# Graph network: edge-softmax attention layer, then mean-aggregation layer, with residuals

A Trainium2 kernel in raw Bass, and a series of changes to it. Each change is traced through the code, then its result is given.

The kernel walks 49 node tiles of 128 rows: the vector and scalar engines normalise `x`, the tensor engine transposes and projects it, GpSimd forms head products, and the vector engine reduces them while the sync queue stores `ho` and `es_st` to DRAM. Edges, sorted by destination when they arrive out of order, then get attention weights through segmented scans. Two further walks gather source rows through an eight-slot ring and sum them per destination tile with one-hot matmuls in PSUM, once weighted and once as a mean. Each engine runs its own instruction stream, and tile buffers come in pairs indexed by `k`. Inside the walks most hand-overs are waits on a semaphore whose count follows the tile or pair number.

## The inputs

The reference program's inputs, by name, type and shape:

~~~text
x: float32 [6250, 512]
src: int32 [100000]
dst: int32 [100000]
edge_attr_8: float32 [100000, 8]
L0_gnn_W: float32 [512, 512]
L0_gnn_b: float32 [512]
L0_gnn_w_att_src: float32 [8, 64]
L0_gnn_w_att_dst: float32 [8, 64]
L1_gnn_W_self: float32 [512, 512]
L1_gnn_W_neigh: float32 [512, 512]
L1_gnn_bias: float32 [512]
L1_gnn_gamma: float32 [512]
L1_gnn_beta: float32 [512]
~~~

## The kernel

This version passes the check below. Parts that the changes do not touch are left out, as marked.

~~~python
import concourse.bass as bass
from concourse import mybir
from contextlib import ExitStack
F32 = mybir.dt.float32
F32R = mybir.dt.float32r
BF16 = mybir.dt.bfloat16
I32 = mybir.dt.int32
ALU = mybir.AluOpType
ACT = mybir.ActivationFunctionType
AX = mybir.AxisListType
N_NODES, N_EDGES, DIM, HEADS = 6250, 100000, 512, 8
HEAD_DIM = DIM // HEADS
P = 128
KC = DIM // P
NT = -(-N_NODES // P)
LAST_ROWS = N_NODES - (NT - 1) * P
CHUNKS = P // HEADS
TILES = -(-N_EDGES // (P * CHUNKS)) * CHUNKS
TPC = TILES // CHUNKS
CHUNK = TPC * P
PAIRS = TILES // 2
LAST_PAIR = (N_EDGES - 1) // (2 * P)
ROWS = TILES // 8
ROW_EDGES = 8 * P
FULL_ROWS = N_EDGES // ROW_EDGES
REST = N_EDGES - FULL_ROWS * ROW_EDGES
FULL_TILES = N_EDGES // P
BUCKETS = NT + 1
PAD_DST = 8000
BIG = 1e38
EPS = 1e-5
SLOPE = 0.2
RING = 8
WEIGHED, WORK = 5, 3
AHEAD = 2
GW = 2 * DIM
EW = HEADS + 1
COUNT_STEPS, PLACE_STEPS = 8, 17
CODE = 512
def wait(eng, sem, value):
    if not (isinstance(value, int) and value <= 0):
        eng.wait_ge(sem, value)
def ring(buf, u, depth, width):
    return buf[:, bass.ds((u % depth) * width, width)]
def gnn_kernel(nc, x, src, dst, dist, w0t, b0, att_src, att_dst, wst, wnt, bias, gamma, beta, out):
    h_tab = nc.dram_tensor("h_tab", (NT * P, DIM), F32).ap()
    es_tab = nc.dram_tensor("es_tab", (NT * P, HEADS), F32).ap()
    x1_tab = nc.dram_tensor("x1_tab", (NT * P, DIM), F32).ap()
    h1_tab = nc.dram_tensor("h1_tab", (NT * P, DIM), F32).ap()
    dst_tab = nc.dram_tensor("dst_tab", (TILES * P, 1), I32).ap()
    src_tab = nc.dram_tensor("src_tab", (TILES * P, 1), I32).ap()
    dist_tab = nc.dram_tensor("dist_tab", (TILES * P, HEADS), F32).ap()
    ctx = ExitStack()
    with ctx:
        def sb(name, shape, dt=F32):
            return ctx.enter_context(nc.sbuf_tensor(name, shape, dt))
        def sem(name):
            return ctx.enter_context(nc.semaphore(name))
# ... lines 59 to 120 left out
        with nc.sbuf_tensor("edf", [P, 2 * CHUNK], F32) as edf:
            pass
        with nc.sbuf_tensor("msg", [P, WEIGHED * GW], F32) as msg:
# ... lines 124 to 129 left out
        ps = [ctx.enter_context(nc.psum_tensor(f"bank{b}", [P, 512], F32)) for b in range(8)]
# ... lines 131 to 196 left out
        def part_of_coef(first, n):
            return coef[:, first:first + n]
# ... lines 199 to 211 left out
        def disorder(eng):
            eng.wait_ge(o_flag, 1)
            c = eng.value_load(flag[0:1, 0:1], min_val=0, max_val=N_EDGES)
            return eng.snap(c)
        def sort_tiles(eng, body):
            body(0, P)
            with eng.Fori(1, FULL_TILES) as t:
                body(t, P)
            body(FULL_TILES, N_EDGES - FULL_TILES * P)
        def bounds(eng, d):
            c = eng.value_load(code[0:1, bass.ds(d, 1)], min_val=0, max_val=LAST_PAIR * CODE + LAST_PAIR)
            lo = nc.s_assert_within(c // CODE, 0, LAST_PAIR, skip_runtime_bounds_check_because="a count of pairs")
            hi = nc.s_assert_within(c % CODE, 0, LAST_PAIR, skip_runtime_bounds_check_because="a count of pairs")
            return eng.snap(lo), eng.snap(hi)
        def rest_of(eng, lo, hi, body):
            with eng.If(lo < hi):
                with eng.Fori(lo + 1, hi + 1) as u:
                    body(u)
                eng.nop()
            eng.nop()
        def second_then_rest(eng, lo, hi, second, between, body, after=None, end=None, last=None):
            second_pair = nc.s_assert_within(lo + 1, 1, LAST_PAIR, skip_runtime_bounds_check_because="lo < hi")
            def if_second(step):
                with eng.If(lo < hi):
                    step()
                    eng.nop()
                eng.nop()
            if_second(lambda: second(second_pair))
            between()
            if after:
                if_second(lambda: after(second_pair))
            with eng.If(lo + 1 < hi):
                with eng.Fori(lo + 2, hi + 1) as u:
                    body(u)
                eng.nop()
            eng.nop()
            if end:
                end()
            if last:
                if_second(lambda: last(hi))
        def node_tiles(eng, body, peeled=2):
            for d in range(peeled):
                body(d, d % 2)
            with eng.Fori(peeled // 2, NT // 2 - 1) as j:
                body(2 * j, 0)
                body(2 * j + 1, 1)
            for d in range(NT - 3, NT):
                body(d, d % 2)
        def tiles_by_two(eng, body):
            for i in range(4):
                body(i, i % 2, i // 2)
            with eng.Fori(2, NT // 2 - 1) as j:
                body(2 * j, 0, j)
                body(2 * j + 1, 1, j)
            for i in range(NT - 3, NT):
                body(i, i % 2, i // 2)
        def from_tile(d, first):
            return not isinstance(d, int) or d >= first
        def in_tiles(d):
            return not isinstance(d, int) or 0 <= d < NT
        def tile_done(eng, d, lo, done_f, done_b):
            eng.wait_ge(done_f, d)
            eng.wait_ge(done_b, lo + WORK)
        def slot_free(eng, firsts, u, done_f, done_b):
            wait(eng, done_f, firsts)
            wait(eng, done_b, u)
        def load_row(eng, row, of, signal):
            eng.dma_start(row[:, :], of.rearrange("(a n) -> a n", a=1).to_broadcast([P, DIM])).then_inc(signal, 16)
        @block.sync
        def _(sp):
            def edge_rows(part, of, width, signal, skip=0):
                n, rest = FULL_ROWS * ROW_EDGES * width, REST * width - skip
                sp.dma_start(part[0:FULL_ROWS, :],
                             of[skip:n + skip].rearrange("(r e) -> r e", r=FULL_ROWS)).then_inc(signal, 16)
                sp.dma_start(part[FULL_ROWS:FULL_ROWS + 1, 0:rest],
                             of[n + skip:n + skip + rest].rearrange("(r e) -> r e", r=1)).then_inc(signal, 16)
            sp.dma_start(xt[0][:, :], x[0:P, :]).then_inc(x_in[0], 16)
            sp.wait_ge(padded, 5)
            edge_rows(dst_c, dst, 1, o_in)
            edge_rows(dst_next, dst, 1, o_in, skip=1)
            sp.dma_start(xt[1][:, :], x[P:2 * P, :]).then_inc(x_in[1], 16)
            def edge_loads(dst, src, dist):
                edge_rows(src_c, src, 1, s_ec)
# ... lines 295 to 300 left out
            def column(of, t, n):
                return of[bass.ds(t * P, n)].rearrange("(p a) -> p a", a=1)
            def feed_count(t, n):
                sp.wait_ge(c_v[0], COUNT_STEPS * t + 1)
                sp.dma_start(dst_col[0:n, :], column(dst, t, n)).then_inc(c_in[0], 16)
            def feed_place(t, n):
                for q in range(3):
                    wait(sp, c_o[q], 16 * t)
                sp.wait_ge(c_v[1], PLACE_STEPS * t + 1)
                sp.dma_start(dst_col[0:n, :], column(dst, t, n)).then_inc(c_in[1], 16)
                sp.dma_start(src_col[0:n, :], column(src, t, n)).then_inc(c_src, 16)
                sp.dma_start(dist_col[0:n, :], dist[bass.ds(t * P, n), :]).then_inc(c_dist, 16)
            fallen = disorder(sp)
            with sp.If(fallen > 0):
                sp.wait_ge(c_pad, 1)
                sort_tiles(sp, feed_count)
                sp.wait_ge(c_start, 1)
                sort_tiles(sp, feed_place)
                for q in range(3):
                    sp.wait_ge(c_o[q], 16 * (FULL_TILES + 1))
                dst_sorted = dst_tab.rearrange("e a -> (e a)")
                edge_rows(dst_c, dst_sorted, 1, s_ec)
                edge_loads(dst_sorted, src_tab.rearrange("e a -> (e a)"), dist_tab)
            with sp.If(fallen < 1):
                sp.sem_inc(s_ec, 32)
                edge_loads(dst, src, dist)
            sp.nop()
            def store(i, k):
                sp.wait_ge(a_h, i + 1)
                sp.dma_start(h_tab[bass.ds(i * P, P), :], ho[k][:, :]).then_inc(h_out[k], 16)
                sp.wait_ge(a_es, i + 1)
                sp.dma_start(es_tab[bass.ds(i * P, P), :], es_st[k][:, :]).then_inc(es_out[k], 16)
            with sp.Fori(0, NT // 2) as j:
                store(2 * j, 0)
                store(2 * j + 1, 1)
            store(NT - 1, 0)
            sp.wait_ge(e_sg, 1)
            def hand(j, k):
                sp.dma_start(st_i[k][:, :], src_g[:, bass.ds(j * CHUNKS, CHUNKS)]).then_inc(st_in[k], 16)
            def move(j, k, n):
                sp.wait_ge(eg_in[k], 16 * CHUNKS * (n + 1))
                sp.dma_start(es_all[:, bass.ds(j * P, P)], es_r[k][:, :]).then_inc(es_mv[k], 16)
            hand(0, 0)
            hand(1, 1)
            sp.wait_ge(e_ev, 20)
            with sp.Fori(0, TPC // 2 - 1) as j:
                move(2 * j, 0, j)
                hand(2 * j + 2, 0)
                move(2 * j + 1, 1, j)
                hand(2 * j + 3, 1)
            move(TPC - 3, 0, TPC // 2 - 1)
            hand(TPC - 1, 0)
            move(TPC - 2, 1, TPC // 2 - 1)
            move(TPC - 1, 0, TPC // 2)
            with sp.Fori(0, PAIRS // RING) as i:
                for k in range(RING):
                    sp.wait_ge(g_in[k], 32 * (i + 1))
                    sp.sem_inc(in0, 1)
            sp.sem_inc(in0, AHEAD - 1)
            sp.dma_start(ws.rearrange("p (k n) -> p k n", k=KC),
# ... lines 361 to 363 left out
            for row, of in ((row_bias, bias), (row_gamma, gamma), (row_beta, beta)):
                load_row(sp, row, of, s_w1)
            with sp.Fori(0, PAIRS // RING) as i:
                for k in range(RING):
                    sp.wait_ge(g_in[k], 32 * (i + 1) + 32 * (PAIRS // RING))
                    sp.sem_inc(in1, 1)
        @block.gpsimd
        def _(pool):
# ... lines 372 to 381 left out
            def place(t, n):
# ... lines 383 to 386 left out
                for q, (tab, col) in enumerate(((dst_tab, dst_col), (src_tab, src_col), (dist_tab, dist_col))):
                    pool.indirect_dma_start(tab, bass.IndirectOffsetOnAxis(ap=place_i, axis=0), col,
                                            None).then_inc(c_o[q], 16)
            with pool.If(disorder(pool) > 0):
                sort_tiles(pool, place)
            pool.nop()
            pool.wait_ge(s_row, 48)
            def products(i, k, n):
                pool.wait_ge(a_h, i + 1)
                wait(pool, a_es, i - 1)
                pool.tensor_tensor(ms[k][:, :], ho[k][:, :], row_as[:, :], ALU.mult).then_inc(a_ms, 1)
                wait(pool, a_ed, i - 1)
                pool.tensor_tensor(md[k][:, :], ho[k][:, :], row_ad[:, :], ALU.mult).then_inc(a_md, 1)
            tiles_by_two(pool, products)
            for k in range(2):
                pool.wait_ge(es_out[k], 16 * ((NT + 1 - k) // 2))
# ... lines 403 to 411 left out
            group(1, 0)
            with pool.Fori(1, TPC // 2) as j:
                group(0, j)
                group(1, j)
            group(0, TPC // 2)
            def gathers(table, landed, idx_ready, used):
                def pair(i, m):
# ... lines 419 to 426 left out
                        ).then_inc(landed[k], 16)
                for m in range(RING):
                    pair(0, m)
                with pool.Fori(1, PAIRS // RING) as i:
                    for m in range(RING):
                        pair(i, m)
            for k in range(2):
                pool.wait_ge(h_out[k], 16 * ((NT + 1 - k) // 2))
            gathers(h_tab, g_in, idx0, msg0)
            for k in range(2):
                pool.wait_ge(h1_out[k], 16 * ((NT + 1 - k) // 2))
            gathers(h1_tab, g_in, idx1, lo1)
        @block.scalar
        def _(act):
            def normalise(i, k, n):
                act.wait_ge(a_mv, i + 1)
                act.activation(sd[k][:, :], mv[k][:, 1:2], ACT.Sqrt, bias=eps_c[:, :]).then_inc(a_sd, 1)
                act.wait_ge(a_nm, i + 1)
                wait(act, a_tr, i - 1)
                act.activation(hn[k][:, :], xt[k][:, :], ACT.Relu, bias=nm[k][:, :],
                               scale=rs[k][:, :]).then_inc(a_h0, 1)
                act.wait_ge(a_tr, i + 1)
                wait(act, a_mm, i - 1)
                act.copy(hT[k][:, :], ps[k][:, :]).then_inc(a_hT, 1)
                if in_tiles(i + 2):
                    rows = LAST_ROWS if isinstance(i, int) and i + 2 == NT - 1 else P
                    act.wait_ge(a_h0, i + 1)
                    act.dma_start(xt[k][0:rows, :], x[bass.ds((i + 2) * P, rows), :]).then_inc(x_in[k], 16)
            act.dma_start(w0[:, :].rearrange("p (k n) -> p k n", k=KC),
                         w0t.rearrange("(k p) n -> p k n", p=P)).then_inc(s_w, 16)
            for row, of in ((row_b0, b0), (row_as, att_src), (row_ad, att_dst)):
                load_row(act, row, of, s_row)
            act.wait_ge(k_cf, 1)
            tiles_by_two(act, normalise)
            def step_d(d, u):
                s = d + u
                act.wait_ge(d_tr, s + 2)
                act.wait_ge(d_mm, s + 1)
                act.copy(ohT_b[:, :], ps[2][:, 0:P].bitcast(BF16)).then_inc(d_cp, 1)
            def tile_d(d, k):
                lo, hi = bounds(act, d)
                step_d(d, lo)
                rest_of(act, lo, hi, lambda u: step_d(d, u))
            act.wait_ge(b_code, 1)
            node_tiles(act, tile_d)
            e_by_group = ex3[:, :, 0:HEADS].rearrange("p (c j) h -> p j c h", j=TPC)
            es_by_group = es_all.rearrange("p (j c h) -> p j c h", c=CHUNKS, h=HEADS)
            act.wait_ge(e_same, 3)
            for g in range(0, TPC, 4):
                m = min(4, TPC - g)
                act.wait_ge(t_x, g // 4 + 1)
                act.copy(e_by_group[:, g:g + m], es_by_group[:, g:g + m])
                act.wait_ge(t_tr, g // 4 + 1)
                act.copy(scan[:, g * P:(g + m) * P], ps[g // 4 % 2][:, 0:m * P]).then_inc(t_cp, 1)
            def stage(u, ready):
                act.copy(idx_ring[:, bass.ds((u % RING) * 2, 2)], src_e[:, bass.ds(2 * u, 2)]).then_inc(ready, 1)
            act.wait_ge(t_v, 22)
            for u in range(RING):
                stage(u, idx0)
            for k in range(2):
                act.dma_start(xt[k][:, :], x[k * P:(k + 1) * P, :]).then_inc(xl[k], 16)
            for g in range(0, TPC, 4):
                act.wait_ge(t_z, g // 4 + 1)
                some = e_by_group[:, g:min(g + 4, TPC)]
                act.activation(some, some, ACT.Exp).then_inc(t_ex, 1)
            def new_pair0(u):
                act.wait_ge(in0, u + 1)
                stage(u + RING, idx0)
            def normalise0(d, k):
                act.wait_ge(f_rr, d + 1)
                wait(act, x1_out[k], 8 * (d - k))
                act.copy(rdeg[:, bass.ds(d, 1)], rr[k][:, HEADS:EW])
                for h in range(HEADS):
                    cols = slice(h * HEAD_DIM, (h + 1) * HEAD_DIM)
                    last = act.activation(hn[k][:, cols], ps[k][:, cols], ACT.Copy, scale=rr[k][:, h:h + 1])
                last.then_inc(f_w, 1)
            def sqrt0(d, k):
                act.wait_ge(f_mv, d + 1)
                act.activation(sd[k][:, :], mv[k][:, 1:2], ACT.Sqrt, bias=eps_c[:, :]).then_inc(f_sd, 1)
                act.dma_start(x1_tab[bass.ds(d * P, P), :], hn[k][:, :]).then_inc(x1_out[k], 16)
            def normed0(d, k):
                act.wait_ge(f_nm, d + 1)
                wait(act, h1_out[k], 8 * (d - k))
                act.activation(ho[k][:, :], hn[k][:, :], ACT.Relu, bias=nm[k][:, :],
                               scale=rs[k][:, :]).then_inc(f_h1, 1)
                act.wait_ge(f_h1, d + 1)
                act.dma_start(h1_tab[bass.ds(d * P, P), :], ho[k][:, :]).then_inc(h1_out[k], 16)
            def tile0(d, k):
                lo, hi = bounds(act, d)
# ... lines 516 to 519 left out
                if from_tile(d, 2):
                    sqrt0(d - 2, k)
                    n = LAST_ROWS if isinstance(d, int) and d == NT - 1 else P
                    act.dma_start(xt[k][0:n, :], x[bass.ds(d * P, n), :]).then_inc(xl[k], 16)
                rest_of(act, lo, hi, lambda u: new_pair0(u + 1))
            new_pair0(0)
# ... lines 526 to 540 left out
            def load_tile(d, k):
                act.dma_start(ho[k][:, :], h1_tab[bass.ds(d * P, P), :]).then_inc(hl[k], 16)
            def load_x1(d, k):
                act.dma_start(xt[k][:, :], x1_tab[bass.ds(d * P, P), :]).then_inc(x1l[k], 16)
            def split(u):
                act.wait_ge(in1, u + 1)
                act.activation(ring(hi_r, u, WORK, GW), ring(g_ring, u, RING, GW), ACT.Copy).then_inc(hi1, 1)
                stage(u + RING, idx1)
            def new_pair1(d, u):
                slot_free(act, d + 1, u, done_f1, done_b1)
                split(u)
            def transposed1(d, k):
                act.wait_ge(m_htr, d + 1)
                wait(act, m_self, d - 1)
                act.copy(hT[k][:, :], ps[4][:, :]).then_inc(m_hT, 1)
                act.wait_ge(m_mtr, d + 1)
                wait(act, m_y, d - 1)
                act.copy(mT[k][:, :], ps[5][:, :]).then_inc(m_mT, 1)
            def mean1(d, k, lo):
                tile_done(act, d + 1, lo, done_f1, done_b1)
                wait(act, m_mtr, d - 1)
                act.activation(hn[k][:, :], ps[k][:, :], ACT.Copy, scale=rdeg[:, bass.ds(d, 1)]).then_inc(m_mn, 1)
            def sqrt1(d, k):
                act.wait_ge(n_mv, d + 1)
                act.activation(sd[k][:, :], mv[k][:, 1:2], ACT.Sqrt, bias=eps_c[:, :]).then_inc(n_sd, 1)
            def normalise1(d, k):
                act.wait_ge(n_nm, d + 1)
                wait(act, y_out[k], 8 * (d - k))
                act.activation(yo[k][:, :], ps[6 + k][:, :], ACT.Identity, bias=nm[k][:, :],
                               scale=rs[k][:, :]).then_inc(n_yn, 1)
            def store1(d, k, n=P):
                act.wait_ge(n_o, d + 1)
                act.dma_start(out[bass.ds(d * P, n), :], yo[k][0:n, :]).then_inc(y_out[k], 16)
            def load_h1(d, k):
                act.dma_start(ho[k][:, :], h1_tab[bass.ds(d * P, P), :]).then_inc(hl[k], 16)
            def load_x1(d, k):
                act.dma_start(xt[k][:, :], x1_tab[bass.ds(d * P, P), :]).then_inc(x1l[k], 16)
            def between1(d, k, lo):
                if in_tiles(d - 4):
# ... lines 580 to 591 left out
            def tile1(d, k):
                lo, hi = bounds(act, d)
                between1(d, k, lo)
                rest_of(act, lo, hi, lambda u: new_pair1(d, u + 1))
# ... lines 596 to 600 left out
            for d in range(NT, NT + 4):
                between1(d, d % 2, LAST_PAIR)
            store1(NT - 1, 0, LAST_ROWS)
            for k in range(2):
                act.wait_ge(y_out[k], 16 * ((NT + 1 - k) // 2))
            act.wait_ge(s_w1, 80)
        @block.tensor
        def _(pe):
# ... lines 609 to 612 left out
            def count(t, n):
                pe.wait_ge(c_v[0], COUNT_STEPS * t + 7)
                mm(ps[0][:, 0:BUCKETS], lo_hot, hi_hot, start=True, stop=True).then_inc(c_pe[0], 1)
            def look_up(t, n):
                pe.wait_ge(c_v[1], PLACE_STEPS * t + 8)
                mm(ps[0][:, 0:BUCKETS], lo_hot, hi_hot, start=True, stop=True)
                mm(ps[3][:, 0:P], ones_m, diag, start=True, stop=True)
                pe.transpose(ps[1][:, 0:P], lo_hot, ident[:, :]).then_inc(c_pe[1], 1)
                pe.wait_ge(c_v[1], PLACE_STEPS * t + 9)
                mm(ps[2][:, 0:BUCKETS], lo_hotT, table, start=True, stop=True).then_inc(c_pe[1], 1)
            with pe.If(disorder(pe) > 0):
                sort_tiles(pe, count)
                pe.wait_ge(c_v[0], COUNT_STEPS * (FULL_TILES + 1))
# ... lines 626 to 640 left out
            def transpose_in(i, k):
                pe.wait_ge(a_h0, i + 1)
                wait(pe, a_hT, i - 1)
                for c in range(KC):
                    last = pe.transpose(ps[k][:, c * P:(c + 1) * P], hn[k][:, c * P:(c + 1) * P], ident[:, :])
                last.then_inc(a_tr, 1)
            def project(i, k, n):
                if in_tiles(i + 1):
                    transpose_in(i + 1, 1 - k)
                pe.wait_ge(a_hT, i + 1)
# ... lines 651 to 655 left out
            transpose_in(0, 0)
            tiles_by_two(pe, project)
            pe.wait_ge(s_dist, 32)
            for b in range(8):
# ... lines 660 to 670 left out
            pe.sem_inc(d_tr, 1)
            pe.sem_inc(d_mm, 1)
            pe.wait_ge(d_split, 5)
            def step_d(d, u):
                s = d + u
                pe.wait_ge(d_oh, s + 1)
                pe.wait_ge(d_cp, s + 1)
                for i in range(2):
                    last = pe.transpose(ps[2][:, i * P // 2:(i + 1) * P // 2].bitcast(BF16),
                                        oh_b[:, i * P:(i + 1) * P], ident_b[:, :])
                last.then_inc(d_tr, 1)
                pe.wait_ge(d_cp, s + 2)
                pe.wait_ge(d_red, s + 1)
                for i in range(2):
                    last = mm(ps[3][:, i * 3 * HEADS:(i + 1) * 3 * HEADS], ohT_b[:, i * P:(i + 1) * P],
                              ed3[:, bass.ds(d * 3 * HEADS, 3 * HEADS)], start=True, stop=True)
                last.then_inc(d_mm, 1)
            def tile_d(d, k):
                lo, hi = bounds(pe, d)
                step_d(d, lo)
                rest_of(pe, lo, hi, lambda u: step_d(d, u))
            pe.wait_ge(b_code, 1)
            pe.sem_inc(d_cp, 1)
            node_tiles(pe, tile_d)
            for g in range(0, TPC, 4):
                pe.wait_ge(t_x, g // 4 + 1)
                wait(pe, t_cp, g // 4 - 1)
                for j in range(g, min(g + 4, TPC)):
                    last = pe.transpose(ps[g // 4 % 2][:, (j - g) * P:(j - g + 1) * P], es_all[:, j * P:(j + 1) * P],
                                        ident[:, :])
                last.then_inc(t_tr, 1)
            pe.wait_ge(t_v, 5)
            for q in range(4):
                last = pe.transpose(ps[2][0:1, q * P:(q + 1) * P], ends[:, q:q + 1], ident[:, :])
            last.then_inc(t_pe, 1)
            pe.wait_ge(t_v, 19)
            for q in range(2):
                last = pe.transpose(ps[3][:, q:q + 1], inits[q][0:1, :], ident[0:1, 0:1])
            last.then_inc(t_pe, 1)
            pe.wait_ge(t_v, 22)
            for g in range(0, TPC, 4):
                wait(pe, t_z, g // 4 - 1)
                for j in range(g, min(g + 4, TPC)):
                    last = pe.transpose(ps[g // 4 % 2][:, (j - g) * P:(j - g + 1) * P], scan[:, j * P:(j + 1) * P],
                                        ident[:, :])
                last.then_inc(t_bt, 1)
            pe.sem_inc(done_a0, 1)
            pe.sem_inc(done_b0, WORK)
            pe.wait_ge(t_co, -(-TPC // 4))
            def add0(k, one_hot, u, t, start):
                mm(ps[k][:, :], one_hot[:, :], msg[:, bass.ds((u % WEIGHED) * GW + t * DIM, DIM)],
                   start=start, stop=True, skip_group_check=True)
                return mm(ps[2 + k][:, 0:EW], one_hot[:, :], ex_buf[:, bass.ds((2 * u + t) * EW, EW)],
                          start=start, stop=True, skip_group_check=True)
            def first0(d, u, k):
                pe.wait_ge(msg0, u + 1)
                pe.wait_ge(hot_f0, d + 1)
                add0(k, oh_first[0], u, 0, True)
                add0(k, oh_first[1], u, 1, False).then_inc(done_f0, 1)
            def step0(u, k):
                pe.wait_ge(msg0, u + 1)
                pe.wait_ge(hot_a0, u)
                add0(k, oh_rest[0], u, 0, False).then_inc(done_a0, 1)
                pe.wait_ge(hot_b0, u)
                add0(k, oh_rest[1], u, 1, False).then_inc(done_b0, 1)
            def tile0(d, k):
                lo, hi = bounds(pe, d)
                wait(pe, f_w, d - 1)
                first0(d, lo, k)
                rest_of(pe, lo, hi, lambda u: step0(u, k))
# ... lines 741 to 745 left out
            def add1(k, one_hot, u, t, start):
                for part in (hi_r, lo_r):
                    last = mm(ps[k][:, :], one_hot[:, :], part[:, bass.ds((u % WORK) * GW + t * DIM, DIM)],
                              start=start and part is hi_r, stop=True, skip_group_check=True)
                return last
            def first1(d, u, k):
                pe.wait_ge(lo1, u + 1)
                pe.wait_ge(hot_f1, d + 1)
                add1(k, ohr_first[0], u, 0, True)
                add1(k, ohr_first[1], u, 1, False).then_inc(done_f1, 1)
            def step1(u, k):
                pe.wait_ge(lo1, u + 1)
                pe.wait_ge(hot_a1, u)
                add1(k, ohr_rest[0], u, 0, False).then_inc(done_a1, 1)
                pe.wait_ge(hot_b1, u)
                add1(k, ohr_rest[1], u, 1, False).then_inc(done_b1, 1)
# ... lines 762 to 780 left out
            def neighbours1(d, k):
                pe.wait_ge(m_mT, d + 1)
                for c in range(KC):
                    last = mm(ps[6 + k][:, :], mT[k][:, c * P:(c + 1) * P], wn[:, c * DIM:(c + 1) * DIM],
                              start=False, stop=(c == KC - 1))
                last.then_inc(m_y, 1)
# ... lines 787 to 792 left out
                def between():
                    if in_tiles(d - 2):
                        neighbours1(d - 2, k)
                    if in_tiles(d - 1):
                        transpose1(d - 1, 1 - k)
# ... lines 798 to 805 left out
        def _(dve):
# ... lines 807 to 828 left out
            def one_hots(q, t, n, per_tile):
                done = [0]
                def step(ins):
                    done[0] += 1
                    ins.then_inc(c_v[q], 1)
                    dve.wait_ge(c_v[q], per_tile * t + done[0])
                if n < P:
                    if q:
                        dve.wait_ge(c_o[0], 16 * t)
                    step(dve.memset(dst_col, NT * P))
                else:
                    step(dve.memset(above[:, BUCKETS:], 0.0))
                dve.wait_ge(c_in[q], 16 * (t + 1))
# ... lines 842 to 848 left out
            def count(t, n):
                step = one_hots(0, t, n, COUNT_STEPS)
                dve.wait_ge(c_pe[0], t + 1)
                step(tt(table, table, ps[0][:, 0:BUCKETS], ALU.add))
            def look_up(t, n):
# ... lines 854 to 865 left out
                step(copy(place_i, place_f))
            with dve.If(disorder(dve) > 0):
                dve.memset(coef[:, :], 0.0).then_inc(o_v, 1)
                dve.wait_ge(o_v, 3)
# ... lines 870 to 900 left out
            def stats(src_t, k, s_st, s_mv, d):
                dve.bn_stats(st[k][:, :], src_t).then_inc(s_st, 1)
                dve.wait_ge(s_st, d + 1)
                dve.sem_inc(v_go, 1)
                dve.bn_aggr(mv[k][:, :], st[k][:, :]).then_inc(s_mv, 1)
            def scale_and_shift(k, s_mv, s_sd, s_rs, s_nm, d):
                dve.wait_ge(s_sd, d + 1)
                dve.reciprocal(rs[k][:, :], sd[k][:, :]).then_inc(s_rs, 1)
                dve.wait_ge(s_rs, d + 1)
                stt(nm[k][:, :], mv[k][:, 0:1], -1.0, rs[k][:, :], ALU.mult, ALU.mult).then_inc(s_nm, 1)
            def moments(i, k, n):
                dve.wait_ge(x_in[k], 16 * (n + 1))
                stats(xt[k][:, :], k, a_st, a_mv, i)
            def shift(i, k):
                wait(dve, a_h0, i - 1)
                scale_and_shift(k, a_mv, a_sd, a_rs, a_nm, i)
            def head_terms(i, k, n):
                dve.wait_ge(a_mm, i + 1)
                wait(dve, h_out[k], 16 * n)
                wait(dve, a_md, i - 1)
                tt(ho[k][:, :], ps[2 + k][:, :], row_b0[:, :], ALU.add).then_inc(a_hb, 1)
                dve.wait_ge(a_hb, i + 1)
                stt(ho[k][:, :], ho[k][:, :], SLOPE, ho[k][:, :], ALU.mult, ALU.max).then_inc(a_h, 1)
            def head_sums(i, k, n):
                dve.wait_ge(a_ms, i + 1)
                wait(dve, es_out[k], 16 * n)
                dve.tensor_reduce(es_st[k][:, :], ms[k][:, :].rearrange("p (h e) -> p h e", h=HEADS), AX.X,
                                  ALU.add).then_inc(a_es, 1)
                dve.wait_ge(a_md, i + 1)
                dve.tensor_reduce(ed_n[:, bass.ds(i * HEADS, HEADS)],
                                  md[k][:, :].rearrange("p (h e) -> p h e", h=HEADS), AX.X, ALU.add).then_inc(a_ed, 1)
            def tile_a(i, k, n):
                if in_tiles(i + 2):
                    moments(i + 2, k, n + 1)
                if in_tiles(i - 2):
                    head_sums(i - 2, k, n - 1)
                if in_tiles(i + 2):
                    shift(i + 2, k)
                head_terms(i, k, n)
            moments(0, 0, 0)
            shift(0, 0)
            moments(1, 1, 0)
            shift(1, 1)
            tiles_by_two(dve, tile_a)
            head_sums(NT - 2, 1, NT // 2 - 1)
            head_sums(NT - 1, 0, NT // 2)
            for b in range(8):
                for q in range(2):
                    dve.wait_ge(e_tr, n + 1)
                    o = coef[:, 0:TILES * HEADS].rearrange("p (a b h) -> p b h a", b=8, h=HEADS)[:, b, 4 * q:4 * q + 4, :]
                    copy(o, ps[4 + n % 2][:, 0:4 * ROWS].rearrange("p (h a) -> p h a", h=4)).then_inc(e_ev, 1)
                    n += 1
            dve.wait_ge(b_mm, 1)
            ts(below, ps[6][0:64, 0:PAIRS], thr_f[0:64, :], None, ALU.is_lt, ALU.add,
               accum_out=cnt[:, :]).then_inc(b_cnt, 1)
            dve.wait_ge(b_tr, 1)
            copy(bnd_f[:, :], ps[7][0:1, 0:64]).then_inc(b_row, 1)
            dve.wait_ge(b_row, 1)
            stt(code_f[:, 0:63], bnd_f[:, 0:63], float(CODE), bnd_f[:, 1:64], ALU.mult, ALU.add).then_inc(b_row, 1)
            dve.wait_ge(b_row, 2)
            copy(code[:, 0:63], code_f[:, 0:63]).then_inc(b_code, 1)
            parts = ed3[:, :].rearrange("p (d q h) -> p q d h", q=3, h=HEADS)
            nodes = ed_n[:, :].rearrange("p (d h) -> p d h", h=HEADS)
            rest = ed_r[:, :].rearrange("p (d h) -> p d h", h=HEADS)
            dve.wait_ge(a_ed, NT)
            copy(parts[:, 0], nodes).then_inc(d_split, 1)
            dve.wait_ge(d_split, 1)
            tt(rest, nodes, parts[:, 0], ALU.subtract).then_inc(d_split, 1)
            dve.wait_ge(d_split, 2)
            copy(parts[:, 1], rest).then_inc(d_split, 1)
# ... lines 971 to 983 left out
            dve.memset(ed_e, 0.0).then_inc(d_zero, 1)
            dve.memset(ex3[:, :, HEADS:EW], 1.0)
            dve.memset(coef[:, TILES * HEADS:], 0.0)
            def new_numbers(d, k):
                ts(iod[k][:, :], iota_f[:, :], first_f[:, bass.ds(d, 1)], None, ALU.add).then_inc(numbers, 1)
            def wait_numbers(walk, d):
                dve.wait_ge(numbers, walk * NT + d + 1)
            def one_hot(o, k, u, t):
                return ts(o, iod[k][:, :], dst_e[:, bass.ds(2 * u + t, 1)], None, ALU.is_equal)
            def hot_d(d, u, k):
                dve.wait_ge(d_tr, d + u + 1)
                one_hot(oh_b[:, 0:P], k, u, 0)
                one_hot(oh_b[:, P:2 * P], k, u, 1).then_inc(d_oh, 1)
            def add_d(s, u):
# ... lines 998 to 1002 left out
                dve.wait_ge(d_red, s + 2)
                o = ed_e[:, bass.ds(2 * u * HEADS, 2 * HEADS)]
                tt(o, o, red[:, :], ALU.add).then_inc(d_add, 1)
            def tile_d(d, k):
# ... lines 1007 to 1009 left out
                hot_d(d, lo, k)
                if not isinstance(d, int) or d >= 1:
                    add_d(d + lo - 1, lo)
                def body(u):
                    hot_d(d, u, k)
                    add_d(d + u - 1, u - 1)
                rest_of(dve, lo, hi, body)
            dve.sem_inc(d_red, 1)
            dve.wait_ge(d_zero, 1)
# ... lines 1019 to 1021 left out
            by_group = "p (c j h) -> p j c h"
            e_by_group = ex3[:, :, 0:HEADS].rearrange("p (c j) h -> p j c h", j=TPC)
            es_by_group = es_all.rearrange("p (j c h) -> p j c h", c=CHUNKS, h=HEADS)
            ed_by_group = ed_e.rearrange(by_group, c=CHUNKS, h=HEADS)
            dve.wait_ge(d_add, NT + LAST_PAIR)
            dve.wait_ge(e_same, 3)
            def forward_piece(g):
                dve.wait_ge(t_cp, g // 4 + 1)
                cols = slice(g * P, min(g + 4, TPC) * P)
                dve.tensor_tensor_scan(fwd[:, cols], same[:, cols], scan[:, cols],
                                       fwd[:, g * P - 1:g * P] if g else -BIG, ALU.min, ALU.max).then_inc(t_f, 1)
                dve.wait_ge(t_f, g // 4 + 1)
            for g in range(0, TPC, 4):
                m = min(4, TPC - g)
                sel = slice(g, g + m)
                for k in range(2):
# ... lines 1038 to 1046 left out
            def link(ins):
                v[0] += 1
                ins.then_inc(t_v, 1)
                dve.wait_ge(t_v, v[0])
            def forward(initial):
                return dve.tensor_tensor_scan(fwd, same[:, 0:CHUNK], scan[:, :], initial, ALU.min, ALU.max)
            def backward(o, initial):
                return dve.tensor_tensor_scan(o[:, ::-1], same[:, CHUNK:0:-1], fwd[:, ::-1], initial, ALU.min, ALU.max)
# ... lines 1055 to 1090 left out
            def weights(g):
                sel = slice(g, min(g + 4, TPC))
                dve.wait_ge(t_ex, g // 4 + 1)
                tt(coef_by_group[:, sel], coef_by_group[:, sel], e_by_group[:, sel], ALU.mult).then_inc(t_co, 1)
            for g in pieces:
                m = min(4, TPC - g)
# ... lines 1097 to 1104 left out
            def weigh(u):
                dve.wait_ge(in0, u + 1)
                tt(ring(msg, u, WEIGHED, GW).rearrange("p (a e) -> p a e", e=HEAD_DIM),
                   ring(g_ring, u, RING, GW).rearrange("p (a e) -> p a e", e=HEAD_DIM),
                   coef[:, bass.ds(2 * u * HEADS, 2 * HEADS)].unsqueeze(2).to_broadcast([P, 2 * HEADS, HEAD_DIM]),
                   ALU.mult).then_inc(msg0, 1)
            def hot_first(walk, d, u, k, bufs, ready, done):
                wait(dve, done, d)
                wait_numbers(walk, d)
                one_hot(bufs[0][:, :], k, u, 0)
                one_hot(bufs[1][:, :], k, u, 1).then_inc(ready, 1)
            def hot_rest(u, k, bufs, ready_a, ready_b, done_a, done_b):
                dve.wait_ge(done_a, u)
                one_hot(bufs[0][:, :], k, u, 0).then_inc(ready_a, 1)
                dve.wait_ge(done_b, u - 1 + WORK)
                one_hot(bufs[1][:, :], k, u, 1).then_inc(ready_b, 1)
            def divisors0(d, k, lo):
                tile_done(dve, d + 1, lo, done_f0, done_b0)
                ts(r9[k][:, :], ps[2 + k][:, 0:EW], 0.5, None, ALU.max).then_inc(f_r9, 1)
                dve.wait_ge(f_r9, d + 1)
                wait(dve, f_w, d - 1)
                dve.reciprocal(rr[k][:, :], r9[k][:, :]).then_inc(f_rr, 1)
            def moments0(d, k):
                dve.wait_ge(f_w, d + 1)
                dve.wait_ge(xl[k], 8 * (d - k) + 16)
                tt(hn[k][:, :], hn[k][:, :], xt[k][:, :], ALU.add).then_inc(f_x1, 1)
                dve.wait_ge(f_x1, d + 1)
                stats(hn[k][:, :], k, f_st, f_mv, d)
            def shift0(d, k):
                wait(dve, f_h1, d - 1)
                scale_and_shift(k, f_mv, f_sd, f_rs, f_nm, d)
            def tile0(d, k):
                lo, hi = bounds(dve, d)
                def hots(u):
                    hot_rest(u, k, oh_rest, hot_a0, hot_b0, done_a0, done_b0)
                def between():
                    if from_tile(d, 1):
                        divisors0(d - 1, 1 - k, lo)
                    if from_tile(d, 2):
                        moments0(d - 2, k)
                    if in_tiles(d + 1):
                        new_numbers(d + 1, 1 - k)
                def end():
                    if in_tiles(d + 1):
                        hot_first(1, d + 1, hi, 1 - k, oh_first, hot_f0, done_f0)
                    if from_tile(d, 2):
                        shift0(d - 2, k)
                def body(u):
                    hots(u)
                    weigh(u + AHEAD - 1)
# ... lines 1155 to 1165 left out
            def new_pair1(u):
                dve.wait_ge(hi1, u + 1)
                tt(ring(lo_r, u, WORK, GW), ring(g_ring, u, RING, GW), ring(hi_r, u, WORK, GW).bitcast(F32),
                   ALU.subtract).then_inc(lo1, 1)
            def moments1(d, k):
                dve.wait_ge(m_y, d + 1)
                stats(ps[6 + k][:, :], k, n_st, n_mv, d)
            def final1(d, k):
# ... lines 1174 to 1178 left out
                dve.wait_ge(x1l[k], 8 * (d - k) + 16)
                tt(yo[k][:, :], yo[k][:, :], xt[k][:, :], ALU.add).then_inc(n_o, 1)
            def between1(d, k):
                if in_tiles(d - 3):
                    moments1(d - 3, 1 - k)
                if in_tiles(d - 4):
                    final1(d - 4, k)
                if in_tiles(d - 3):
                    scale_and_shift(1 - k, n_mv, n_sd, n_rs, n_nm, d - 3)
            def tile1(d, k):
                lo, hi = bounds(dve, d)
                def hots(u):
                    hot_rest(u, k, ohr_rest, hot_a1, hot_b1, done_a1, done_b1)
                def body(u):
                    hots(u)
                    new_pair1(u + 1)
                def between():
                    between1(d, k)
                    if in_tiles(d + 1):
                        if from_tile(d, 1):
                            tile_done(dve, d, lo, done_f1, done_b1)
                        new_numbers(d + 1, 1 - k)
                        hot_first(2, d + 1, hi, 1 - k, ohr_first, hot_f1, done_f1)
# ... lines 1202 to 1210 left out
def kernel(x, src, dst, edge_attr_8, L0_gnn_W, L0_gnn_b, L0_gnn_w_att_src, L0_gnn_w_att_dst,
# ... lines 1212 to 1224 left out
    args = [nc.dram_tensor(k, a.shape, mybir.dt.from_np(a.dtype), kind="ExternalInput").ap()
            for k, a in arrays.items()]
    out = nc.dram_tensor("out", (N_NODES, DIM), F32, kind="ExternalOutput").ap()
# ... lines 1228 to 1230 left out
~~~

## The check

Each version is built for the chip and then run in the instruction-level simulator with its race detector on. The run must end, and the outputs must be finite and agree with the reference within bounds. A version can fail by a data race (a PSUM bank conflict among them), a semaphore race, a deadlock, NaN or inf, wrong values, a read of memory that it has not written, or a refusal by the build. The simulator fills memory that was never written with NaN and refuses most reads of bytes that still belong to an earlier tile.

## Change 1, to the kernel above

~~~diff
--- before.py
+++ after.py
@@ -930,19 +930,18 @@
                 dve.tensor_reduce(ed_n[:, bass.ds(i * HEADS, HEADS)],
                                   md[k][:, :].rearrange("p (h e) -> p h e", h=HEADS), AX.X, ALU.add).then_inc(a_ed, 1)
             def tile_a(i, k, n):
+                head_terms(i, k, n)
                 if in_tiles(i + 2):
                     moments(i + 2, k, n + 1)
-                if in_tiles(i - 2):
-                    head_sums(i - 2, k, n - 1)
+                if in_tiles(i - 1):
+                    head_sums(i - 1, 1 - k, n - k)
                 if in_tiles(i + 2):
                     shift(i + 2, k)
-                head_terms(i, k, n)
             moments(0, 0, 0)
             shift(0, 0)
             moments(1, 1, 0)
             shift(1, 1)
             tiles_by_two(dve, tile_a)
-            head_sums(NT - 2, 1, NT // 2 - 1)
             head_sums(NT - 1, 0, NT // 2)
             for b in range(8):
                 for q in range(2):
~~~

In `tile_a`, `head_terms` now comes first, and the sums of the previous tile follow as `head_sums(i - 1, 1 - k, n - k)`, with the separate `head_sums(NT - 2, ...)` removed. Two things are to be checked: whether the `a_mm` that `head_terms` awaits can arrive before `shift(i + 2, k)` runs, and whether the `es_out` count that `head_sums` awaits equals the earlier stores from that `es_st` buffer.

`shift(0, 0)` and `shift(1, 1)` precede the walk, and `tile_a` of tile i - 1 ends with the shift of tile i + 1. On the tensor engine `project` for tile i runs `transpose_in(i + 1, 1 - k)`, which awaits `a_h0` at i + 2. The scalar engine raises that after `a_nm` reaches i + 2, the count given by the shift of tile i + 1. `head_terms` therefore does not depend on `shift(i + 2, k)`.

Tile i - 1 has (i - 1) // 2 earlier stores from its buffer. With i = 2n + k that is n - 1 for k = 0 and n for k = 1, while `n - k` gives n and n - 1. At i = 1 the value is -1 and `wait` emits nothing.

At i = 2 the call is `head_sums(1, 1, 1)`, awaiting `es_out[1]` at 16. The first 16 come from `store(1, 1)`, behind `sp.wait_ge(a_es, i + 1)`, that is 2. `a_es` stands at 1, and its second increment belongs to the waiting reduction itself. The circle closes. Odd tiles from i = 3 await one store too few, but i = 2 comes first.

Verdict: it deadlocks.

Result: the version deadlocked.

~~~text
DeadlockException: Deadlock detected!
simulate(): machine quiescent with 7 timeline(s) still parked — deadlock:
  Core 0: DVE waits for SP, SP waits for DVE.
  The program has branches, so an instruction said to be still to come may never run.
  Core 0: DVE is stuck at I-7118 (TensorReduce, kernel.py:927): es_out1 (Sem127) is 0 and must be >= 16. SP I-224 (DMACopy, kernel.py:332) would add 16, but comes 1 instruction after I-11732, where SP is stuck.
  Core 0: SP is stuck at I-11732 (FusedRegOps, just before kernel.py:332): a_es (Sem141) is 1 and must be >= 2. DVE I-7118 (TensorReduce, kernel.py:927) would add 1, but DVE is stuck at it; 7 more instructions would add to it.
[cut]
~~~

## Change 2, to the kernel above

~~~diff
--- before.py
+++ after.py
@@ -258,13 +258,12 @@
             for d in range(NT - 3, NT):
                 body(d, d % 2)
         def tiles_by_two(eng, body):
-            for i in range(4):
-                body(i, i % 2, i // 2)
-            with eng.Fori(2, NT // 2 - 1) as j:
+            body(0, 0, 0)
+            body(1, 1, 0)
+            with eng.Fori(1, NT // 2) as j:
                 body(2 * j, 0, j)
                 body(2 * j + 1, 1, j)
-            for i in range(NT - 3, NT):
-                body(i, i % 2, i // 2)
+            body(NT - 1, 0, NT // 2)
         def from_tile(d, first):
             return not isinstance(d, int) or d >= first
         def in_tiles(d):
@@ -330,9 +329,17 @@
                 sp.dma_start(h_tab[bass.ds(i * P, P), :], ho[k][:, :]).then_inc(h_out[k], 16)
                 sp.wait_ge(a_es, i + 1)
                 sp.dma_start(es_tab[bass.ds(i * P, P), :], es_st[k][:, :]).then_inc(es_out[k], 16)
-            with sp.Fori(0, NT // 2) as j:
+            def load(i, k, n=P):
+                sp.wait_ge(a_h0, i - 1)
+                sp.dma_start(xt[k][0:n, :], x[bass.ds(i * P, n), :]).then_inc(x_in[k], 16)
+            with sp.Fori(0, NT // 2 - 1) as j:
+                load(2 * j + 2, 0)
                 store(2 * j, 0)
+                load(2 * j + 3, 1)
                 store(2 * j + 1, 1)
+            load(NT - 1, 0, LAST_ROWS)
+            store(NT - 3, 0)
+            store(NT - 2, 1)
             store(NT - 1, 0)
             sp.wait_ge(e_sg, 1)
             def hand(j, k):
@@ -448,10 +455,6 @@
                 act.wait_ge(a_tr, i + 1)
                 wait(act, a_mm, i - 1)
                 act.copy(hT[k][:, :], ps[k][:, :]).then_inc(a_hT, 1)
-                if in_tiles(i + 2):
-                    rows = LAST_ROWS if isinstance(i, int) and i + 2 == NT - 1 else P
-                    act.wait_ge(a_h0, i + 1)
-                    act.dma_start(xt[k][0:rows, :], x[bass.ds((i + 2) * P, rows), :]).then_inc(x_in[k], 16)
             act.dma_start(w0[:, :].rearrange("p (k n) -> p k n", k=KC),
                          w0t.rearrange("(k p) n -> p k n", p=P)).then_inc(s_w, 16)
             for row, of in ((row_b0, b0), (row_as, att_src), (row_ad, att_dst)):
@@ -929,20 +932,26 @@
                 dve.wait_ge(a_md, i + 1)
                 dve.tensor_reduce(ed_n[:, bass.ds(i * HEADS, HEADS)],
                                   md[k][:, :].rearrange("p (h e) -> p h e", h=HEADS), AX.X, ALU.add).then_inc(a_ed, 1)
-            def tile_a(i, k, n):
-                if in_tiles(i + 2):
-                    moments(i + 2, k, n + 1)
-                if in_tiles(i - 2):
-                    head_sums(i - 2, k, n - 1)
-                if in_tiles(i + 2):
-                    shift(i + 2, k)
-                head_terms(i, k, n)
             moments(0, 0, 0)
             shift(0, 0)
             moments(1, 1, 0)
             shift(1, 1)
-            tiles_by_two(dve, tile_a)
+            head_terms(0, 0, 0)
+            moments(2, 0, 1)
+            head_sums(0, 0, 0)
+            shift(2, 0)
+            head_terms(1, 1, 0)
+            with dve.Fori(1, NT // 2) as j:
+                moments(2 * j + 1, 1, j)
+                head_sums(2 * j - 1, 1, j - 1)
+                shift(2 * j + 1, 1)
+                head_terms(2 * j, 0, j)
+                moments(2 * j + 2, 0, j + 1)
+                head_sums(2 * j, 0, j)
+                shift(2 * j + 2, 0)
+                head_terms(2 * j + 1, 1, j)
             head_sums(NT - 2, 1, NT // 2 - 1)
+            head_terms(NT - 1, 0, NT // 2)
             head_sums(NT - 1, 0, NT // 2)
             for b in range(8):
                 for q in range(2):
~~~

The change peels fewer tiles in `tiles_by_two`, moves the `xt` loads from the scalar queue to the sync queue, and writes out the vector engine's tile order by hand. Two things are to be checked: whether each `load` on sync is reached without a preceding `store` awaiting vector work behind that tile's `moments`, and whether each `head_terms` follows the `shift` that `project` needs for its `transpose_in`.

Sync runs `load(2)`, `store(0)`, `load(3)`, `store(1)` and so on, so `load(i)` has the store of tile i - 3 in front. That store awaits `a_h` and `a_es` at i - 2, raised by the terms and sums of tile i - 3. The vector order repeats as terms of i - 2, moments of i, sums of i - 2, shift of i, terms of i - 1. Both increments thus precede the moments of tile i. The load's own wait, `a_h0` at i - 1, needs the shift of i - 2, which is earlier still, and it keeps `xt[k]` until `normalise` has read it.

`project` for tile i transposes tile i + 1, which needs the shift of i + 1. `shift(1, 1)` precedes `head_terms(0, 0, 0)`, and `shift(2, 0)` precedes `head_terms(1, 1, 0)`. In the loop `shift(2 * j + 1, 1)` precedes `head_terms(2 * j, 0, j)`, and `shift(2 * j + 2, 0)` precedes `head_terms(2 * j + 1, 1, j)`, up to j = 23. Tile 48 is an integer, so `in_tiles(49)` is false. The `head_sums` counts 0, j - 1, j, 23 and 24 all equal i // 2.

Verdict: it passes the check.

Result: the version passed the check.

## Change 3, to the kernel above

~~~diff
--- before.py
+++ after.py
@@ -930,19 +930,18 @@
                 dve.tensor_reduce(ed_n[:, bass.ds(i * HEADS, HEADS)],
                                   md[k][:, :].rearrange("p (h e) -> p h e", h=HEADS), AX.X, ALU.add).then_inc(a_ed, 1)
             def tile_a(i, k, n):
+                head_terms(i, k, n)
                 if in_tiles(i + 2):
                     moments(i + 2, k, n + 1)
-                if in_tiles(i - 2):
-                    head_sums(i - 2, k, n - 1)
+                if in_tiles(i - 1):
+                    head_sums(i - 1, 1 - k, n - 1 + k)
                 if in_tiles(i + 2):
                     shift(i + 2, k)
-                head_terms(i, k, n)
             moments(0, 0, 0)
             shift(0, 0)
             moments(1, 1, 0)
             shift(1, 1)
             tiles_by_two(dve, tile_a)
-            head_sums(NT - 2, 1, NT // 2 - 1)
             head_sums(NT - 1, 0, NT // 2)
             for b in range(8):
                 for q in range(2):
~~~

In `tile_a`, `head_terms` now comes first, and the sums of the previous tile follow as `head_sums(i - 1, 1 - k, n - 1 + k)`, with the separate `head_sums(NT - 2, ...)` removed. Two things are to be checked: whether the `es_out` count awaited for either `k` equals the earlier stores from that `es_st` buffer, and whether `head_terms` can get its `a_mm` before `shift(i + 2, k)` runs.

`store` adds 16 to `es_out[k]` for each tile kept in `es_st[k]`, so tile i - 1 must await (i - 1) // 2 stores. With i = 2n + k that is n - 1 for k = 0 and n for k = 1, exactly `n - 1 + k`. The calls run `head_sums(0, 0, 0)`, `head_sums(1, 1, 0)`, `head_sums(2, 0, 1)` and end in the walk with `head_sums(47, 1, 23)`; the line after it adds tile 48 with 24. The store awaited at step i is that of tile i - 3. It needs `a_es` at i - 2, raised in `tile_a` of tile i - 2. Each tile is summed once, in order.

`project` for tile i runs `transpose_in(i + 1, 1 - k)`, which needs `a_h0` at i + 2 and so the shift of tile i + 1. That shift ends the preceding `tile_a`, or is `shift(1, 1)` for tile 0. The `h_out` wait in `head_terms` concerns the store of tile i - 2, behind the sums store of tile i - 3, whose sums are already done. No wait points at later vector work.

Verdict: it passes the check.

Result: the version passed the check.

## Change 4, on top of change 3

~~~diff
--- before.py
+++ after.py
@@ -258,9 +258,9 @@
             for d in range(NT - 3, NT):
                 body(d, d % 2)
         def tiles_by_two(eng, body):
-            for i in range(4):
-                body(i, i % 2, i // 2)
-            with eng.Fori(2, NT // 2 - 1) as j:
+            body(0, 0, 0)
+            body(1, 1, 0)
+            with eng.Fori(1, NT // 2 - 1) as j:
                 body(2 * j, 0, j)
                 body(2 * j + 1, 1, j)
             for i in range(NT - 3, NT):
@@ -934,7 +934,7 @@
                 if in_tiles(i + 2):
                     moments(i + 2, k, n + 1)
                 if in_tiles(i - 1):
-                    head_sums(i - 1, 1 - k, n - 1 + k)
+                    head_sums(i - 1, 1 - k, n - k)
                 if in_tiles(i + 2):
                     shift(i + 2, k)
             moments(0, 0, 0)
~~~

The change peels two tiles instead of four at the front of `tiles_by_two`, starting its loop at 1, and passes `n - k` as the last argument of `head_sums` in `tile_a`. Two things are to be checked: whether tiles 2 and 3 keep correct waits and guards with a register index, and whether the `es_out` count awaited equals the earlier stores from that `es_st` buffer.

`in_tiles` returns true for any register index. The loop now covers j = 1 to 22, tiles 2 to 45, so i - 1 is at least 1 and i + 2 at most 47: true is the right answer. Tile 46 stays an integer, so its `rows` test still selects `LAST_ROWS`. `wait` drops only integers at or below 0, and for tiles 2 and 3 `i - 1` is 1 and 2, as numbers or in registers. The peeling holds.

In `tile_a` the sums are those of tile i - 1. In the first pass, `body(2 * j, 0, j)` with j = 1 calls `head_sums` for tile 1 with buffer 1 and count `n - k` = 1. It awaits `es_out[1]` at 16, though tile 1 is the first stored from `es_st[1]`. Sync reaches `store(1, 1)` and holds at `sp.wait_ge(a_es, i + 1)`, needing 2. `a_es` is 1, from tile 0, and the reduction for tile 1 must add the next. Vector and sync wait on each other. Tile 3 would await one store too few, but it follows in the same pass and is never reached.

Verdict: it deadlocks.

Result: the version deadlocked.

~~~text
DeadlockException: Deadlock detected!
simulate(): machine quiescent with 6 timeline(s) still parked — deadlock:
  Core 0: DVE waits for SP, SP waits for DVE.
  The program has branches, so an instruction said to be still to come may never run.
  Core 0: DVE is stuck at I-7083 (TensorReduce, kernel.py:927): es_out1 (Sem127) is 0 and must be >= 16. SP I-224 (DMACopy, kernel.py:332) would add 16, but comes 1 instruction after I-11637, where SP is stuck.
  Core 0: SP is stuck at I-11637 (FusedRegOps, just before kernel.py:332): a_es (Sem141) is 1 and must be >= 2. DVE I-7083 (TensorReduce, kernel.py:927) would add 1, but DVE is stuck at it; 5 more instructions would add to it.
[cut]
~~~
